# A change to a kernel

A Trainium2 kernel in Tile. Each change is traced through the code before it is run; then its result is given, and at the end why.

## The inputs

From the reference program:

~~~python
kernel_name = 'mk_hybrid_d1_jaxref_r8_64bb93'
~~~

The reference program's inputs, by name, type and shape:

~~~text
L0_attn_a_x: float32 [8, 512, 128]
L0_attn_a_Wq: float32 [128, 128]
L0_attn_a_Wk: float32 [128, 128]
L0_attn_a_Wv: float32 [128, 128]
L0_attn_a_Wb: float32 [16, 128]
L0_attn_a_Wo: float32 [128, 128]
L0_attn_a_conv_q: float32 [128, 4]
L0_attn_a_conv_k: float32 [128, 4]
L0_attn_a_conv_v: float32 [128, 4]
L0_attn_a_o_norm_w: float32 [8]
L0_attn_b_Wq: float32 [128, 128]
L0_attn_b_Wk: float32 [128, 128]
L0_attn_b_Wv: float32 [128, 128]
L0_attn_b_Wo: float32 [128, 128]
L0_attn_b_bo: float32 [128]
L0_ffn_Wg: float32 [128, 8]
L0_ffn_W1: float32 [8, 128, 256]
L0_ffn_W2: float32 [8, 256, 128]
~~~

## The kernel

This version passes the check below. Parts that the changes do not touch are left out, as marked.

~~~python
import math
import re
from contextlib import ExitStack
import concourse.bass as bass
import concourse.tile as tile
from concourse import mybir
from concourse.masks import make_identity
from concourse._compat import with_exitstack
F32 = mybir.dt.float32
BF16 = mybir.dt.bfloat16
I32 = mybir.dt.int32
AF = mybir.ActivationFunctionType
ALU = mybir.AluOpType
AX = mybir.AxisListType
PSUM = bass.MemoryType.PSUM
DRAM = bass.MemoryType.DRAM
P = 128
NH = 16
HD = 8
NB = 8
CH = 64
HB = 4
NE = 8
NF = 256
V1 = HD + 1
TK = 4
SUB = 4
LANES = 4
LEAD = 4
ROWS = 8
AHEAD_BY = 3
GENERAL = 5
SETS = 3
BUSY = 0.7
TAPS_ON = ("DVE", "DVE", "DVE")
TURNED = 1
QUERIES_ON_POOL = ()
ELU_ON_POOL = ()
CORRECTED_ON_POOL = tuple(range(8))
TAPS_ON_PE = 4
SUMS_ON_POOL = ()
PREPARED_ON_POOL = ()
VALUES_ON_POOL = ()
ADDED_ON_PE = ()
AHEAD_OF = 0
PLANS = 4
LANDS = 3.4
PASSES = (
# ... lines 49 to 51 left out
FAVOURED = {
    ("b", 1): -9, ("b", 2): -10, ("b", 4): 13, ("b", 5): -9, ("b", 6): 201, ("b", 7): -13, ("b", 7.5): 9,
    ("beside",): -2, ("f", 3): -4, ("f", 4): 27, ("f", 5): 4, ("f", 6): -3, ("f", 7): 34, ("f", 7.5): -5,
    ("g", 0): 9, ("g", 2): 13, ("g", 3): 32, ("g", 4): -4, ("g", 7): 2, ("outputs",): 17, ("prepare", 2): 3,
    ("prepare", 4): 6, ("prepare", 6): -1, ("recur", 3): -80, ("recur", 5): -11, ("recur", 7): -90,
}
HALVED = (7,)
LN_EPS = 1e-5
ATT_A_EPS = 1e-6
ATT_B_EPS = 1e-5
TABLES = ("exp", "silu", "sqrt")
TABLE_OF = {AF.Exp: "exp", AF.Tanh: "exp", AF.Silu: "silu", AF.Sqrt: "sqrt"}
def snapped(us):
    return math.floor(us * 1e6 + 0.5) / 1e6
class Event:
    at = None
    causes = ()
class Stream:
    def __init__(self, state, key, part, steps):
        self.state, self.key, self.part, self.steps = state, key, part, steps
        self.on = None
        self.done = self.spawned = 0
class Weaver:
    def __init__(self, chains, favoured, ahead=0.0):
        self.chains, self.favoured, self.ahead = chains, favoured, ahead
        self.clock = {}
        self.table = None
        self.stream = Stream(None, (), None, None)
        self.now, self.on, self.lag = 0.0, None, 0.0
        self.since, self.causes = 0.0, []
        self.live = []
        self.steps = []
        self.waiting = None
    def took(self, engine, us, lag=0.1, table=None, lands=0.0):
        start = max(self.clock.get(engine, 0.0), self.now if engine == self.on else self.seen())
        if table and table != self.table:
            self.table = table
            start += 1.3
        start = snapped(start)
        self.clock[engine] = start + us
        step = self.stream.key, self.stream.done
        self.steps.append((engine, us, table, self.waited(engine), step, start))
        self.stream.done += 1
        self.now, self.on, self.lag = start + us + lands, engine, lag
        self.since, self.causes = self.now, [(len(self.steps) - 1, lands, lag, engine)]
    def waited(self, engine=None):
        moved = self.now - self.since
        return [(i, us + moved + (0.0 if on == engine else lag)) for i, us, lag, on in self.causes]
    def seen(self):
        return self.now + self.lag
    def goes_on(self, at):
        if at > self.seen():
            self.now, self.on, self.lag = at, None, 0.0
# ... lines 105 to 112 left out
        for i, us, lag, on in self.causes + [(i, us, 0.0, None) for i, us in causes]:
# ... lines 114 to 117 left out
    def state(self):
        return self.now, self.on, self.lag, self.since, self.causes
    def spawn(self, steps, part=None):
        ended = Event()
        def run():
            yield from steps
            ended.at, ended.causes = self.seen(), self.waited()
        of = self.stream
        self.live.append(Stream(self.state(), (of.key, of.spawned), part or of.part, run()))
        of.spawned += 1
        return ended
    def run(self):
        def start(s):
            at, was_on, lag = s.state[:3]
            if isinstance(s.on, Event):
                return max(at + lag, s.on.at)
            engine = "ACT" if s.on in TABLES else s.on
            at = max(at + (lag if was_on != engine else 0.0), self.clock.get(engine, 0.0))
            return at + (1.3 if s.on in TABLES and s.on != self.table else 0.0)
        def order(s):
            behind = self.chains.get((s.key, s.done), 0.0) + self.favoured.get(s.part, 0)
            return -behind, starts[s]
        while self.live:
# ... lines 141 to 144 left out
            one = min((s for s in able if starts[s] <= soon), key=order)
            if one.on == "PE" and self.waiting:
                self.waiting(starts[one] - self.clock.get("PE", 0.0))
            self.stream = one
# ... lines 149 to 158 left out
    def behind(self):
        length = [step[1] for step in self.steps]
        for n in range(len(length) - 1, -1, -1):
            for i, us in self.steps[n][3]:
                length[i] = max(length[i], self.steps[i][1] + us + length[n])
        return {step[4]: us for step, us in zip(self.steps, length)}
# ... lines 165 to 170 left out
        free = dict.fromkeys(self.clock, end)
# ... lines 172 to 185 left out
class Slots:
    def __init__(self, weaver, pool, shape, key, n, held=None):
        self.weaver, self.pool, self.shape, self.key, self.held = weaver, pool, shape, key, held
        self.free = [(0.0, i) for i in range(n)]
        self.freed = Event()
        self.causes = {i: () for i in range(n)}
        self.taken = {}
    def take(self, name):
        while not self.free:
            yield self.freed
        at, i = min(self.free)
        self.free.remove((at, i))
        self.weaver.joins(at, self.causes[i])
        if self.held:
            t = self.held[i]
        else:
            t = self.pool.tile(self.shape, F32, tag=f"{self.key}{i}", name=f"{self.key}_{name}")
        self.taken[id(t)] = t, i
        return t
    def give(self, t):
        _, i = self.taken.pop(id(t))
        self.free.append((self.weaver.seen(), i))
        self.causes[i] = self.freed.causes = self.weaver.waited()
        self.freed.at = self.weaver.seen()
        self.freed = Event()
class Shape:
    def __init__(self, shape):
        self.shape = tuple(shape)
    def __getitem__(self, index):
        index = index if isinstance(index, tuple) else (index,)
        kept = [
            len(range(*i.indices(n))) if isinstance(i, slice) else 1
            for i, n in zip(index, self.shape) if not isinstance(i, int)
        ]
        return Shape(kept + list(self.shape[len(index) :]))
    def rearrange(self, pattern, **sizes):
        old, new = (
            [part.strip("()").split() for part in re.findall(r"\(.*?\)|\w+", side)]
            for side in pattern.split("->")
        )
        for parts, n in zip(old, self.shape):
            known = math.prod(sizes[p] for p in parts if p in sizes)
            sizes.update({p: n // known for p in parts if p not in sizes})
        return Shape(math.prod(sizes[p] for p in parts) for parts in new)
    def unsqueeze(self, at):
        return Shape(self.shape[:at] + (1,) + self.shape[at:])
    def to_broadcast(self, shape):
        return Shape(shape)
class Quiet:
    def tile(self, shape, *args, **kw):
        return Shape(shape)
    def value_load(self, *args, **kw):
        return 0
    def __getattr__(self, name):
        return self
    def __call__(self, *args, **kw):
        return self
    def __enter__(self):
        return self
    def __exit__(self, *args):
        pass
class Timed:
    def __init__(self, weaver, engine, key):
        self.weaver, self.engine, self.key = weaver, engine, key
    def __getattr__(self, op):
        call = getattr(self.engine, op)
        def issue(*args, **kw):
            r = call(*args, **kw)
            self.weaver.took(*duration(self.key, op, args, kw))
            return r
        return issue
def free_size(ap):
    n = 1
    for d in ap.shape[1:]:
        n *= d
    return n
# ... lines 262 to 296 left out
        for _ in range(n):
# ... lines 298 to 318 left out
):
    nc = tc.nc
    B, T, D = x.shape
    NCH = T // CH
    ND = NH * HD
    const = ctx.enter_context(tc.tile_pool(name="const", bufs=1))
    dram = ctx.enter_context(tc.tile_pool(name="dram", bufs=2, space=DRAM))
    xp = ctx.enter_context(tc.tile_pool(name="xp", bufs=LEAD + 2))
    work = ctx.enter_context(tc.tile_pool(name="work", bufs=1))
    small = ctx.enter_context(tc.tile_pool(name="small", bufs=1))
    pair = ctx.enter_context(tc.tile_pool(name="pair", bufs=2))
    slots = ctx.enter_context(tc.tile_pool(name="slots", bufs=1))
    ps = ctx.enter_context(tc.tile_pool(name="ps", bufs=1, space=PSUM))
    factors = ps.tile([P, 2, 2, SUB, TK, HD], F32, name="factors")
    spawn = weaver.spawn
    pe = Timed(weaver, nc.tensor, "PE")
# ... lines 335 to 339 left out
    ones = const.tile([P, P], BF16, name="ones")
    nc.vector.memset(ones, 1.0)
    wa = const.tile([P, 3 * D + NH], F32, name="wa")
    nc.sync.dma_start(wa, a_wT)
    cw = const.tile([P, 3, 4], F32, name="cw")
    nc.scalar.dma_start(cw, a_conv)
    woa = const.tile([P, D], F32, name="woa")
    nc.scalar.dma_start(woa, a_woT)
    onw = const.tile([P, 1], F32, name="onw")
    nc.scalar.dma_start(onw, a_onorm)
    wg = const.tile([P, NE + 1], F32, name="wg")
    nc.scalar.dma_start(wg[:, 0:NE], f_wg)
    nc.vector.memset(wg[:, NE:], -(float(D) ** -1.5))
    resident = [const.tile([P, 2 * NF], F32, name=f"resident_{e}") for e in range(NE)]
    wb = const.tile([P, 3 * D], F32, name="wb")
    wob = const.tile([P, D], F32, name="wob")
    bob = const.tile([P, D], F32, name="bob")
    ident = const.tile([P, P], F32, name="ident")
    make_identity(nc, ident)
    centre = const.tile([P, P], F32, name="centre")
    nc.vector.tensor_scalar(centre, ident, 1.0 / D, None, ALU.subtract)
    squares = const.tile([P, D], BF16, name="squares")
    nc.vector.tensor_scalar(woa, woa, onw, None, ALU.mult)
    tri = const.tile([P, P], F32, name="tri")
# ... lines 364 to 368 left out
    hmask = const.tile([P, ND + NH], F32, name="hmask")
# ... lines 370 to 380 left out
    rank = const.tile([P, HB, NE], F32, name="rank")
    for e in range(NE):
        nc.vector.memset(rank[:, :, e : e + 1], float(NE - e))
    mhalf = const.tile([P, HB], F32, name="mhalf")
    nc.gpsimd.memset(mhalf, -0.5)
    wc = [resident[NE - 3 + s].rearrange("p (k d) -> p k d", k=4) for s in range(3)]
    late = const.tile([P, NB, 3], F32, name="late")
    nc.gpsimd.memset(late, 0.0)
    halo = const.tile([P, 3, NB, 3], F32, name="halo")
    nc.gpsimd.memset(halo, 0.0)
    sbd = const.tile([P, NB, ND + NH], F32, name="sbd")
    v1s = [const.tile([P, ND + NH], F32, name=f"v1_{i}") for i in range(3)]
    for i in range(3):
        nc.gpsimd.memset(v1s[i][:, ND:], 1.0)
    def held_in(n, shape, key, pool_=slots):
        return Slots(weaver, pool_, shape, key, n)
    banks = held_in(GENERAL, [P, 512], "s", ps)
    long_banks = held_in(7 - GENERAL, [P, 512], "y", ps)
    ys = held_in(4, [P, NB, CH], "y")
    cvs = held_in(2, [P, NB, CH + 3], "cv")
# ... lines 401 to 452 left out
    def centred(w, n, name):
        pt = yield from banks.take(f"cw_{name}")
        yield "PE"
        pe.matmul(pt[:, 0:n], centre, w, start=True, stop=True)
        yield "ACT"
        act.copy(w, pt[:, 0:n])
        banks.give(pt)
    xts = {}
    done = {}
    def fired(*key):
        return done.setdefault(key, Event())
    def fire(*key):
        fired(*key).at, fired(*key).causes = weaver.seen(), weaver.waited()
    def all_of(events):
        for e in events:
            yield e
    def layer_norm(xt, name, tag):
        mean = small.tile([P, HB], F32, tag="mean" + tag, name=f"mean_{name}")
# ... lines 471 to 476 left out
        ss = small.tile([P, HB], F32, tag="ss" + tag, name=f"ss_{name}")
# ... lines 478 to 483 left out
        rs = small.tile([P, 2, HB], F32, tag="rs" + tag, name=f"rs_{name}")
# ... lines 485 to 490 left out
        xn = work.tile([P, HB, D], F32, tag="xn" + tag, name=f"xn_{name}")
# ... lines 492 to 498 left out
    def inverse_deviation(xt, mean, name, tag):
        nb = xt.shape[1]
        ss = small.tile([P, HB], F32, tag="ss" + tag, name=f"ss_{name}")[:, 0:nb]
        for j in range(nb):
            yield "ACT"
            act.activation(
                squares, xt[:, j, :], AF.Square, bias=mean[:, j : j + 1], scale=float(D) ** -0.5,
                accum_out=ss[:, j : j + 1],
            )
        rs = small.tile([P, HB], F32, tag="rs" + tag, name=f"rs_{name}")[:, 0:nb]
        yield "POOL"
        pool.tensor_scalar(rs, ss, LN_EPS, None, ALU.add)
        pool.tensor_tensor(rs, rs, mhalf[:, 0:nb], ALU.pow)
        weaver.took("POOL", 0.8)
        return rs
    def transposed(src, dst, name, n=None):
        n = n or src.shape[1]
        pt = yield from banks.take(f"pt_{name}")
        yield "PE"
        for j in range(n):
            pe.transpose(pt[:, j * P : (j + 1) * P], src[:, j, :], ident)
        yield "ACT"
        act.copy(dst[:, 0 : n * P], pt[:, 0 : n * P])
        banks.give(pt)
    def in_units(dram, c, i):
        return dram[:, c * CH : (c + 1) * CH, :].rearrange("(j i) t d -> i t j d", i=2)[i]
    NS = CH // TK
    ready = {}
    def prepare(c):
        n = f"a{c}"
        scr = dram.tile([3, NB, NH * HD, CH], F32, tag="scr", name=f"scr_{c}")
        scb = dram.tile([NB, NH, CH], F32, tag="scb", name=f"scb_{c}")
        scn = dram.tile([3, NB, NH, CH], F32, tag="scn", name=f"scn_{c}")
        xt = xp.tile([P, HB, D], F32, tag="x", name=f"x_{n}")
# ... lines 533 to 537 left out
        xnT = work.tile([P, NB, CH + 3], F32, tag="xnTa", name=f"xnT_{n}")
# ... lines 539 to 550 left out
        y_of, of = {}, {}
        def taken():
            if c >= AHEAD_BY:
                yield fired("delta", c - AHEAD_BY)
            if c > 0:
                yield fired("backed", c - 1)
            of["qk"] = pair.tile([P, 2, HD, CH], F32, tag="qk", name=f"qk_{c}", bufs=1)
            of["vv"] = pair.tile([P, HD, CH], F32, tag="vv", name=f"vv_{c}", bufs=1)
            of["be"] = pair.tile([P, CH], F32, tag="be", name=f"be_{c}", bufs=1)
            of["kq"] = pair.tile([P, 2, CH, HD], F32, tag="kq", name=f"kq_{c}", bufs=AHEAD_BY)
            of["sq"] = [
                pair.tile([P, CH, HD], F32, tag=f"t8{s}", name=f"sq_{c}_{s}", bufs=1) for s in range(2)
            ]
            of["nrm"] = pair.tile([P, 2, CH], F32, tag="nrm", name=f"nrm_{c}", bufs=AHEAD_BY)
            of["qks"] = pair.tile([P, TK, NS], F32, tag="qk0", name=f"qk0_{c}", bufs=AHEAD_BY)
            fire("room", c)
        room = spawn(taken())
        def over_heads(src, to, i):
            pb = yield from banks.take(f"pn_{n}_{i}")
            bt = yield from ys.take(f"nt_{n}_{i}")
            yield "PE"
            pe.matmul(pb[:NH, :], hmask[:, ND:], src, start=True, stop=True)
            fire("over heads", c, i)
            yield "ACT"
            act.copy(bt[:NH], pb[:NH, :].rearrange("p (b t) -> p b t", b=NB))
            banks.give(pb)
            yield "SP"
            sp.dma_start(scn[i].rearrange("b h t -> h b t"), bt[:NH])
            ys.give(bt)
            yield "SP"
            sp.dma_start(to, scn[i].rearrange("b h t -> (b h) t"))
        def norms_of(s, y):
            yield fired("room", c)
            flat = of["sq"][s].rearrange("p t d -> p (t d)")
            yield "ACT"
            act.activation(flat, y.rearrange("p b t -> p (b t)"), AF.Square)
            fire("squared", c, s)
            nrm = of["nrm"]
            yield from over_heads(flat, nrm[:, s], s)
            yield "DVE"
            dve.tensor_scalar(nrm[:, s], nrm[:, s], ATT_A_EPS * ATT_A_EPS, None, ALU.max)
            fire("norms", c, s)
        def q_by_k():
# ... lines 594 to 596 left out
            pq = pair.tile([P, CH, HD], F32, tag="t80", name=f"pq_{c}", bufs=1)
# ... lines 598 to 600 left out
            for to, i, j in ((0, 0, 0), (1, 1, 1), (2, 1, 0), (3, 2, 3)):
                yield "POOL"
                pool.tensor_tensor(by_step[:, :, to], yq[:, :, :, i], yk[:, :, :, j], ALU.mult)
            ys.give(y_of[0])
            ys.give(y_of[1])
            fire("y free", c)
            yield from over_heads(flat, of["qks"].rearrange("p i s -> p (i s)"), 2)
        def beta():
            pb = yield from banks.take(f"pb_{n}")
            if c > 0:
                yield fired("y free", c - 1)
            bt = yield from ys.take(f"bt_{n}")
            yield "PE"
            pe.matmul(pb[:NH, :], wa[:, 3 * D :], xnT[:, :, 3:], start=True, stop=True)
            fire("projected", c, 3)
            yield "exp"
            act.activation(
                bt[:NH], pb[:NH, :].rearrange("p (b t) -> p b t", b=NB), AF.Tanh, scale=0.5
            )
            banks.give(pb)
            yield "SP"
            sp.dma_start(scb.rearrange("b h t -> h b t"), bt[:NH])
            ys.give(bt)
            yield fired("room", c)
            yield "SP"
            sp.dma_start(of["be"], scb.rearrange("b h t -> (b h) t"))
        def convolved(s):
            if c < TAPS_ON_PE:
                yield tapped[0]
                pp = yield from banks.take(f"pp_{n}_{s}")
                for k in range(4):
                    yield "PE"
                    pe.matmul(
                        pp, wc[s][:, k, :], xnT[:, :, k : k + CH], start=(k == 0), stop=(k == 3)
                    )
                fire("projected", c, s)
                if c > 0:
                    yield fired("y free", c - 1)
                y = yield from ys.take(f"{n}_{s}")
                yield "silu"
                act.activation(y, pp.rearrange("p (b t) -> p b t", b=NB), AF.Silu)
                banks.give(pp)
            else:
                if c == TAPS_ON_PE > 0:
                    ph = yield from banks.take(f"pl_{n}_{s}")
                    yield "PE"
                    pe.matmul(ph[:, 0 : 3 * NB], wa[:, s * D : (s + 1) * D], late, start=True, stop=True)
                    yield "ACT"
                    act.copy(halo[:, s].rearrange("p b t -> p (b t)"), ph[:, 0 : 3 * NB])
                    banks.give(ph)
                pp = yield from banks.take(f"pp_{n}_{s}")
                yield "PE"
                pe.matmul(pp, wa[:, s * D : (s + 1) * D], xnT[:, :, 3:], start=True, stop=True)
                fire("projected", c, s)
                pp3 = pp.rearrange("p (b t) -> p b t", b=NB)
                if c > TAPS_ON_PE:
                    yield fired("halo", c - 1, s)
                cv = yield from cvs.take(f"{n}_{s}")
                yield "POOL"
                pool.tensor_copy(cv[:, :, 0:3], halo[:, s])
                yield "ACT"
                act.copy(cv[:, :, 3:], pp3)
                if c > 0:
                    yield fired("y free", c - 1)
                y = yield from ys.take(f"{n}_{s}")
                yield "ACT"
                act.mul(y, pp3, cw[:, s, 3:4])
                banks.give(pp)
                on = TAPS_ON[s]
                for k in range(3):
                    if on == "DVE":
                        yield "DVE"
                        dve.scalar_tensor_tensor(
                            y, cv[:, :, k : k + CH], cw[:, s, k : k + 1], y, ALU.mult, ALU.add
                        )
                    else:
                        tap = yield from ys.take(f"tap_{n}_{s}_{k}")
                        yield "ACT"
                        act.mul(tap, cv[:, :, k : k + CH], cw[:, s, k : k + 1])
                        yield "POOL"
                        pool.tensor_tensor(y, y, tap, ALU.add)
                        ys.give(tap)
                yield "POOL"
                pool.tensor_copy(halo[:, s], cv[:, :, CH:])
                fire("halo", c, s)
                cvs.give(cv)
                yield "silu"
                act.activation(y, y, AF.Silu)
# ... lines 689 to 707 left out
        def back():
            yield landed[0]
            yield fired("norms", c, 1)
            nrm, be, vv, qks, kq = (of[k] for k in ("nrm", "be", "vv", "qks", "kq"))
            qn, kn = kq[:, 0], kq[:, 1]
            rk = pair.tile([P, CH], F32, tag="rk", name=f"rk_{c}", bufs=1)
            yield "sqrt"
            act.activation(rk, nrm[:, 1], AF.Sqrt, scale=4.0)
            yield "DVE"
            dve.reciprocal(rk, rk)
            br = pair.tile([P, CH], F32, tag="br", name=f"br_{c}", bufs=1)
            yield landed[2]
            yield "DVE"
            dve.scalar_tensor_tensor(br, be, 1.0, rk, ALU.add, ALU.mult)
            dve.scalar_tensor_tensor(rk, br, -2.0, rk, ALU.mult, ALU.mult)
            yield "DVE"
            W = pair.tile([P, CH, 2 * HD], F32, tag="W", name=f"W_{c}", bufs=AHEAD_BY)
            dve.tensor_tensor(W[:, :, 0:HD], kn, rk.unsqueeze(2).to_broadcast([P, CH, HD]), ALU.mult)
            yield landed[1]
            yield "POOL" if c in VALUES_ON_POOL else "DVE"
            (pool if c in VALUES_ON_POOL else dve).tensor_tensor(
                W[:, :, HD:].rearrange("p t m -> p m t"), vv,
                br.unsqueeze(1).to_broadcast([P, HD, CH]), ALU.mult,
            )
            steps = "p (s i) d -> p s i d"
            W4, k4, q4 = (t.rearrange(steps, i=TK) for t in (W, kn, qn))
            W2, k2 = (t.rearrange(steps, i=2) for t in (W, kn))
            NP = CH // 2
            spare = pair.tile([P, CH, HD], F32, tag="spare", name=f"spare_{c}", bufs=1)
            w01 = spare.rearrange("p t d -> p (t d)").rearrange("p (s d) -> p s d", s=NP)
            pr = spare[:, 0:NP]
            kk = pair.tile([P, CH], F32, tag="kk", name=f"kk_{c}", bufs=1)
            yield "DVE"
            dve.tensor_tensor(pr, W2[:, :, 1, 0:HD], k2[:, :, 0, :], ALU.mult)
            yield "DVE"
            dve.tensor_reduce(kk[:, 0:NP], pr, AX.X, ALU.add)
            yield "DVE"
            dve.tensor_tensor(
# ... lines 746 to 757 left out
            yield "DVE"
            dve.tensor_reduce(kk2, pr, AX.X, ALU.add)
            taken = spare.rearrange("p (s i w) d -> p s i (w d)", i=2, w=2)
            for j in range(2):
                yield "POOL" if c in PREPARED_ON_POOL else "DVE"
                (pool if c in PREPARED_ON_POOL else dve).tensor_tensor(
                    taken, W4[:, :, j, :].unsqueeze(2).to_broadcast([P, NS, 2, 2 * HD]),
                    kk2[:, :, :, j].unsqueeze(3).to_broadcast([P, NS, 2, 2 * HD]), ALU.mult,
                )
                yield "DVE"
                dve.tensor_tensor(W4[:, :, 2:4, :], W4[:, :, 2:4, :], taken, ALU.add)
            yield landed[3]
            ready[c] = W4, k4, q4, nrm, qks
            fire("ready", c)
            yield products
# ... lines 773 to 787 left out
                def centring():
                    yield from centred(wg[:, 0:NE], NE, "wg")
                    yield fired("wb")
                    yield from centred(wb, 3 * D, "wb")
                    for e in range(NE):
                        yield fired("expert", e)
                        yield from centred(resident[e][:, 0:NF], NF, f"w1_{e}")
                    fire("resident")
                spawn(centring())
    oTs = {}
    def projections(c, g, Wp, knp):
        pj = yield from pjs.take(f"{c}_{g}")
        kt = yield from kts.take(f"{c}_{g}")
        Wk = factors[:, g % 2, 0]
        def values():
            yield "ACT"
            act.copy(Wk, Wp[:, g * SUB : (g + 1) * SUB, :, 0:HD])
            yield "ACT"
            act.copy(pj[:, :, :, :, HD], Wp[:, g * SUB : (g + 1) * SUB, :, HD:])
            yield "ACT"
            act.copy(kt.rearrange("p s d i -> p s i d"), knp[:, g * SUB : (g + 1) * SUB])
        return pj, Wk, kt, spawn(values(), ("values",))
    def beside(slot, S):
        yield "ACT"
        act.copy(slot, S)
    def recurring():
        after = yield from sts.take("0_0")
        nc.vector.memset(after[:, 0], 0.0)
        for c in range(NCH):
# ... lines 817 to 822 left out
            o = pair.tile([P, CH, HD], F32, tag="o", name=f"o_{c}")
# ... lines 824 to 826 left out
            for g in range(NS // SUB):
# ... lines 828 to 840 left out
                for s in range(SUB):
                    S = st[:, s]
# ... lines 843 to 866 left out
                pjs.give(pj)
                def outputs(
                    st=st, c=c, g=g, s0=s0, op=op, qnp=qnp, vns=vns, vg=vg,
                    copied=None if last else after
                ):
                    def keep():
                        weaver.goes_on(weaver.now + 2.0)
                        if c > 0:
                            yield fired("vn", c - 1)
                        if not vns:
                            vns.append(pair.tile([P, NS, TK, HD], F32, tag="vn", name=f"vn_{c}", bufs=1))
                        yield "ACT"
                        act.copy(vns[0][:, s0 : s0 + SUB], vg)
# ... lines 880 to 914 left out
    def ending(c, vns, o, op, nrm, qk, summed):
# ... lines 916 to 921 left out
        oc = pair.tile([P, NS, TK, HD], F32, tag="so", name=f"oc_{c}", bufs=1)
        dve, on = (pool, "POOL") if c in CORRECTED_ON_POOL else (dve_, "DVE")
# ... lines 924 to 936 left out
        so = pair.tile([P, CH, HD], F32, tag="so", name=f"so_{c}", bufs=1)
# ... lines 938 to 940 left out
        rms = pair.tile([P, CH], F32, tag="rms", name=f"rms_{c}", bufs=1)
        yield "DVE"
        dve.tensor_reduce(rms, so, AX.X, ALU.add)
        dve.scalar_tensor_tensor(rms, nrm[:, 0], ATT_A_EPS * HD * HD, rms, ALU.mult, ALU.add)
        yield "sqrt"
        act.activation(rms, rms, AF.Sqrt, scale=1.0 / HD)
        yield "DVE"
        dve.reciprocal(rms, rms)
        on = pair.tile([P, HD, CH], F32, tag="so", name=f"on_{c}", bufs=1)
        dve.tensor_tensor(
            on.rearrange("p m t -> p t m"), o, rms.unsqueeze(2).to_broadcast([P, CH, HD]), ALU.mult
        )
        if c >= 2:
            yield fired("added", c - 2)
        sco = dram.tile([NB, NH * HD, CH], F32, tag="sco", name=f"sco_{c}")
        yield "SP"
        sp.dma_start(sco.rearrange("b (h m) t -> (b h) m t", m=HD), on)
        oT = work.tile([P, NB, CH], F32, tag="oT", name=f"oT_{c}", bufs=2)
        yield "SP"
# ... lines 960 to 962 left out
    def all_experts(xt, xnT, wk, hots, name, tag, m_):
        nb = xt.shape[1]
        cb = small.tile([P, HB, NE], F32, tag="base" + tag, name=f"cb_{name}")[:, 0:nb]
        yield "DVE"
        dve.tensor_tensor(
            hots, hots, wk.unsqueeze(3).to_broadcast([P, 2, nb, NE]), ALU.mult
        )
        dve.tensor_tensor(
            cb, hots[:, 0], hots[:, 1], ALU.add
        )
        scaled = {}
        scw = dram.tile([NE, HB * P], F32, tag="scw", name=f"scw_{name}")
        def spread():
            pt = yield from banks.take(f"pw_{name}")
            yield "PE"
            pe.transpose(pt[0 : nb * NE, 0:P], cb.rearrange("p b e -> p (b e)"), ident)
            cT = small.tile([HB * NE, P], F32, tag="cT", name=f"cT_{name}", bufs=2)[0 : nb * NE]
            yield "ACT"
            act.copy(cT, pt[0 : nb * NE, 0:P])
            banks.give(pt)
            yield "SP"
            for b in range(nb):
                sp.dma_start(
                    scw[:, b * P : (b + 1) * P], cT[b * NE : (b + 1) * NE]
                )
                last = weaver.now
                weaver.now -= LANDS
            weaver.now = last
# ... lines 991 to 1012 left out
        py = yield from long_banks.take(f"py_{name}")
        summed = None
        for i in range(2 * NE):
# ... lines 1016 to 1022 left out
            if f == 1:
                wts.give(scaled[e])
                if e + 4 < NE:
                    turned[e + 4] = spawn(expert(e + 4))
            def second(i=i, e=e, f=f, ph=ph, hT=hT, before=summed):
                yield "ACT"
                act.activation(hT[:, 0 : nb * P], ph[:, 0 : nb * P], AF.Relu)
                banks.give(ph)
                if before:
                    yield before
                yield "PE"
                pe.matmul(
                    py[:, 0 : nb * P], resident[e][:, NF + f * D : NF + (f + 1) * D], hT[:, 0 : nb * P],
                    start=(i == 0), stop=(i == 2 * NE - 1),
                )
                hTs.give(hT)
# ... lines 1039 to 1053 left out
    def moe(xt, name, tag):
        nb = xt.shape[1]
        xnT_ = yield from xns.take(f"xnT_{name}")
        xnT = xnT_.rearrange("p b d -> p (b d)")
# ... lines 1058 to 1060 left out
        m_ = ms[own]
        pl = yield from long_banks.take(f"pl_{name}")
        yield "PE"
        for j in range(nb):
            pe.matmul(
                pl[:, j * (NE + 1) : (j + 1) * (NE + 1)], xnT[:, j * P : (j + 1) * P], wg,
                start=True, stop=True,
            )
        shape = [P, nb, NE]
        def tl(key):
            return small.tile([P, HB, NE], F32, tag=key + tag, name=f"{key}_{name}")[:, 0:nb]
        def row(key):
            return small.tile([P, HB], F32, tag=key + tag, name=f"{key}_{name}")[:, 0:nb]
        def over_experts(r):
            return r.unsqueeze(2).to_broadcast(shape)
        lg = pl[:, 0 : nb * (NE + 1)].rearrange("p (b e) -> p b e", b=nb)[:, :, 0:NE]
        mean = small.tile([P, HB], F32, tag="mean" + tag, name=f"mean_{name}")[:, 0:nb]
# ... lines 1078 to 1080 left out
        def deviation(tag=tag):
            scales["rs"] = yield from inverse_deviation(xt, mean, name, tag)
        scaling = spawn(deviation())
        hots = small.tile([P, 2, HB, NE], F32, tag="hots" + tag, name=f"hots_{name}")[:, :, 0:nb]
        def first_of_largest(p, k):
            m, hot = row(f"m{k}"), hots[:, k]
            yield "DVE"
            dve.tensor_reduce(m, p, AX.X, ALU.max)
            dve.tensor_tensor(hot, p, over_experts(m), ALU.is_ge)
            dve.tensor_tensor(hot, hot, rank[:, 0:nb], ALU.mult)
            r = row(f"r{k}")
            yield "DVE"
            dve.tensor_reduce(r, hot, AX.X, ALU.max)
            dve.tensor_tensor(hot, hot, over_experts(r), ALU.is_equal)
            return m
        m1 = yield from first_of_largest(lg, 0)
        lg2 = tl("lg2")
        yield "DVE"
        dve.scalar_tensor_tensor(lg2, hots[:, 0], -3.0e38, lg, ALU.mult, ALU.add)
        m2 = yield from first_of_largest(lg2, 1)
        yield fired("resident")
        wk = small.tile([P, 2, HB], F32, tag="wk" + tag, name=f"wk_{name}")[:, :, 0:nb]
        def relative():
            p2 = row("p2")
            yield "DVE"
            dve.tensor_tensor(p2, m2, m1, ALU.subtract)
            yield scaling
            rs = scales["rs"]
            yield "DVE"
            dve.tensor_tensor(p2, p2, rs, ALU.mult)
            yield "exp"
            act.activation(p2, p2, AF.Exp)
            yield "DVE"
            dve.scalar_tensor_tensor(wk[:, 0], p2, 1.0, p2, ALU.add, ALU.max)
            dve.reciprocal(wk[:, 0], wk[:, 0])
            dve.tensor_tensor(wk[:, 1], p2, wk[:, 0], ALU.mult)
            dve.tensor_tensor(wk, wk, rs.unsqueeze(1).to_broadcast([P, 2, nb]), ALU.mult)
        yield from relative()
        long_banks.give(pl)
        yield from all_experts(xt, xnT_, wk, hots, name, tag, m_)
        sets.give(own)
    def add_projected(xt, lhsT, w, name):
        nb = xt.shape[1]
        po = yield from banks.take(f"po_{name}")
        yield "PE"
        whole = name in ADDED_ON_PE
        rows = xt.rearrange("p b d -> p (b d)")
        if whole:
            pe.matmul(po[:, 0 : nb * D], ident, rows, start=True, stop=False)
        start = not whole
        for j in range(nb):
            pe.matmul(
                po[:, j * D : (j + 1) * D], lhsT[:, j], w, start=start, stop=start or j + 1 == nb
            )
        if whole:
            yield "ACT"
            act.copy(rows, po[:, 0 : nb * D])
        else:
            yield "DVE"
            dve.tensor_tensor(rows, rows, po[:, 0 : nb * D], ALU.add)
        banks.give(po)
    def attend(c, lo, i, xnT, rs, nrs, att):
        j = lo + i
        n, at = f"b{c}_{j}", i
        if c > 0:
            yield fired("state", c - 1, j)
        ph = yield from phs.take(n)
        v1 = yield from vs.take(n)
        mn = yield from mns.take(n)
        pp = yield from banks.take(f"pp_{n}")
# ... lines 1151 to 1158 left out
        act.activation(mn, mn, AF.Exp, scale=-1.0)
# ... lines 1160 to 1200 left out
        def by_q_itself():
            pk = yield from banks.take(f"pk_{n}")
            yield "PE"
            pe.matmul(pk[:, 0:D], tri, ph[:, D:], start=True, stop=True)
            yield "DVE"
            dve.tensor_tensor(qs[:, 1024:], pk[:, 0:D], ph[:, 0:D], ALU.mult)
            banks.give(pk)
        def turn():
            yield from transposed(ph.rearrange("p (i d) -> p i d", i=2), qT, f"q_{n}", 1)
        both = [spawn(by_q(g)) for g in range(2)]
# ... lines 1211 to 1233 left out
        sums = nd if c == 0 else pS
# ... lines 1235 to 1246 left out
        def keep():
            if c + 1 < NCH:
                sb = sbd[:, 2 * j : 2 * j + 2, :]
                for i in range(2):
                    rows = slice(i * CH, (i + 1) * CH)
                    pu = yield from banks.take(f"pu_{n}_{i}")
                    yield "PE"
                    pe.matmul(
                        pu[:, 0 : ND + NH], ph[rows, D:], v1[rows], start=True, stop=(c == 0)
                    )
                    if c > 0:
                        pe.matmul(pu[:, 0 : ND + NH], ident, sb[:, i], start=False, stop=True)
                    yield "DVE"
                    dve.tensor_tensor(sb[:, i], pu[:, 0 : ND + NH], hmask, ALU.mult)
                    banks.give(pu)
                fire("state", c, j)
            phs.give(ph)
            vs.give(v1)
        spawn(keep())
    def rows_of(c):
        return (0, HB // 2) if c in HALVED else (0,)
    def linear_attention(c, lo, xt, tag):
        nb = xt.shape[1]
# ... lines 1270 to 1272 left out
        xnT_ = yield from xns.take(f"xnT_{n}")
        xnT = xnT_.rearrange("p b d -> p (b d)")
# ... lines 1275 to 1281 left out
        mean = small.tile([P, HB], F32, tag="mean" + tag, name=f"mean_{n}")[:, 0:nb]
# ... lines 1283 to 1285 left out
        rs = yield from inverse_deviation(xt, mean, n, tag)
        nrs = small.tile([P, HB], F32, tag="nrs" + tag, name=f"nrs_{n}")[:, 0:nb]
# ... lines 1288 to 1293 left out
        yield from all_of([spawn(attend(c, lo, j, xnT, rs, nrs, att)) for j in range(nb)])
# ... lines 1295 to 1315 left out
        xt = xts[c][:, lo : lo + nb]
# ... lines 1317 to 1327 left out
    def keep_busy(gap):
        if gap < 0.6 or not banks.free:
            return
        at, i = min(banks.free)
        gap -= max(0.0, at - weaver.clock.get("PE", 0.0))
        n = int(BUSY * gap / 0.22)
        if n > 0:
            banks.free.remove((at, i))
            pt = ps.tile([P, 4, P], F32, tag=f"s{i}", name="busy")
# ... lines 1337 to 1352 left out
_OUTS = [((8, 512, 128), "float32")]
def kernel(**inputs):
# ... lines 1355 to 1361 left out
    laid = {
# ... lines 1363 to 1366 left out
        "a_onorm": _np.tile(g[a + "o_norm_w"], NH)[:, None],
# ... lines 1368 to 1376 left out
    for name, v in laid.items():
        v = _np.ascontiguousarray(v)
        arrays[f"in_{name}_dram"] = v
        args.append(nc.dram_tensor(f"in_{name}_dram", v.shape, _mybir.dt.from_np(v.dtype), kind="ExternalInput").ap())
    for i, (shape, dtype) in enumerate(_OUTS):
        dt = _mybir.dt.from_np(_np.dtype(dtype))
        args.append(nc.dram_tensor(f"out_{i}_dram", shape, dt, kind="ExternalOutput").ap())
# ... lines 1384 to 1388 left out
~~~

## The check

Each version is built for the chip and then run in the instruction-level simulator with its race detector on. The run must end, and the outputs must be finite and agree with the reference within bounds. A version can fail by a data race, a semaphore race, a deadlock, NaN or inf, wrong values, a read of memory that it has not written, or a refusal by the build. The simulator fills memory that was never written with NaN and refuses most reads of bytes that still belong to an earlier tile. Tile gives a tile its slot at its first write; tiles of one tag take their slots in the order in which the code first writes them, while other ready work may be reordered; a deadlock over slots is found when the kernel is built.

## Change 1, to the kernel above

~~~diff
--- before.py
+++ after.py
@@ -32,15 +32,12 @@
 GENERAL = 5
 SETS = 3
 BUSY = 0.7
-TAPS_ON = ("DVE", "DVE", "DVE")
 TURNED = 1
 QUERIES_ON_POOL = ()
 ELU_ON_POOL = ()
-CORRECTED_ON_POOL = tuple(range(8))
+CORRECTED_ON_POOL = ()
 TAPS_ON_PE = 4
 SUMS_ON_POOL = ()
-PREPARED_ON_POOL = ()
-VALUES_ON_POOL = ()
 ADDED_ON_PE = ()
 AHEAD_OF = 0
 PLANS = 4
@@ -50,10 +47,17 @@
     (35, 0.1, {}),
 )
 FAVOURED = {
-    ("b", 1): -9, ("b", 2): -10, ("b", 4): 13, ("b", 5): -9, ("b", 6): 201, ("b", 7): -13, ("b", 7.5): 9,
-    ("beside",): -2, ("f", 3): -4, ("f", 4): 27, ("f", 5): 4, ("f", 6): -3, ("f", 7): 34, ("f", 7.5): -5,
-    ("g", 0): 9, ("g", 2): 13, ("g", 3): 32, ("g", 4): -4, ("g", 7): 2, ("outputs",): 17, ("prepare", 2): 3,
-    ("prepare", 4): 6, ("prepare", 6): -1, ("recur", 3): -80, ("recur", 5): -11, ("recur", 7): -90,
+    ("b", 0): 365, ("b", 3): 20, ("b", 4): 25, ("b", 5): -8, ("b", 6): -10, ("b", 7): -22, ("b", 7.5): 10,
+    ("beside",): -5,
+    ("ending",): 4,
+    ("f", 0): -43, ("f", 1): 17, ("f", 2): -3, ("f", 3): -3, ("f", 4): -3, ("f", 5): 15, ("f", 6): 309, ("f",
+    7): -32, ("f", 7.5): 29,
+    ("g", 0): -5, ("g", 3): -13, ("g", 4): -37, ("g", 5): -2, ("g", 6): -15, ("g", 7): 321, ("g", 7.5): 170,
+    ("prepare", 0): -5, ("prepare", 1): -2, ("prepare", 2): -22, ("prepare", 3): 10, ("prepare", 5): -6,
+    ("prepare", 7): -10,
+    ("recur", 0): 105, ("recur", 1): 98, ("recur", 2): -19, ("recur", 3): -7, ("recur", 4): 10, ("recur", 5):
+    -47, ("recur", 6): 15, ("recur", 7): -28,
+    ("values",): 14,
 }
 HALVED = (7,)
 LN_EPS = 1e-5
@@ -566,8 +570,8 @@
             fire("room", c)
         room = spawn(taken())
         def over_heads(src, to, i):
+            bt = yield from ys.take(f"nt_{n}_{i}")
             pb = yield from banks.take(f"pn_{n}_{i}")
-            bt = yield from ys.take(f"nt_{n}_{i}")
             yield "PE"
             pe.matmul(pb[:NH, :], hmask[:, ND:], src, start=True, stop=True)
             fire("over heads", c, i)
@@ -606,10 +610,10 @@
             fire("y free", c)
             yield from over_heads(flat, of["qks"].rearrange("p i s -> p (i s)"), 2)
         def beta():
-            pb = yield from banks.take(f"pb_{n}")
             if c > 0:
                 yield fired("y free", c - 1)
             bt = yield from ys.take(f"bt_{n}")
+            pb = yield from banks.take(f"pb_{n}")
             yield "PE"
             pe.matmul(pb[:NH, :], wa[:, 3 * D :], xnT[:, :, 3:], start=True, stop=True)
             fire("projected", c, 3)
@@ -627,6 +631,9 @@
         def convolved(s):
             if c < TAPS_ON_PE:
                 yield tapped[0]
+                if c > 0:
+                    yield fired("y free", c - 1)
+                y = yield from ys.take(f"{n}_{s}")
                 pp = yield from banks.take(f"pp_{n}_{s}")
                 for k in range(4):
                     yield "PE"
@@ -634,9 +641,6 @@
                         pp, wc[s][:, k, :], xnT[:, :, k : k + CH], start=(k == 0), stop=(k == 3)
                     )
                 fire("projected", c, s)
-                if c > 0:
-                    yield fired("y free", c - 1)
-                y = yield from ys.take(f"{n}_{s}")
                 yield "silu"
                 act.activation(y, pp.rearrange("p (b t) -> p b t", b=NB), AF.Silu)
                 banks.give(pp)
@@ -648,44 +652,35 @@
                     yield "ACT"
                     act.copy(halo[:, s].rearrange("p b t -> p (b t)"), ph[:, 0 : 3 * NB])
                     banks.give(ph)
+                if c > 0:
+                    yield fired("y free", c - 1)
+                y = yield from ys.take(f"{n}_{s}")
+                if c > TAPS_ON_PE:
+                    yield fired("halo", c - 1, s)
+                cv = yield from cvs.take(f"{n}_{s}")
                 pp = yield from banks.take(f"pp_{n}_{s}")
                 yield "PE"
                 pe.matmul(pp, wa[:, s * D : (s + 1) * D], xnT[:, :, 3:], start=True, stop=True)
                 fire("projected", c, s)
                 pp3 = pp.rearrange("p (b t) -> p b t", b=NB)
-                if c > TAPS_ON_PE:
-                    yield fired("halo", c - 1, s)
-                cv = yield from cvs.take(f"{n}_{s}")
                 yield "POOL"
                 pool.tensor_copy(cv[:, :, 0:3], halo[:, s])
                 yield "ACT"
                 act.copy(cv[:, :, 3:], pp3)
-                if c > 0:
-                    yield fired("y free", c - 1)
-                y = yield from ys.take(f"{n}_{s}")
                 yield "ACT"
-                act.mul(y, pp3, cw[:, s, 3:4])
-                banks.give(pp)
-                on = TAPS_ON[s]
+                act.mul(pp3, pp3, cw[:, s, 3:4])
                 for k in range(3):
-                    if on == "DVE":
-                        yield "DVE"
-                        dve.scalar_tensor_tensor(
-                            y, cv[:, :, k : k + CH], cw[:, s, k : k + 1], y, ALU.mult, ALU.add
-                        )
-                    else:
-                        tap = yield from ys.take(f"tap_{n}_{s}_{k}")
-                        yield "ACT"
-                        act.mul(tap, cv[:, :, k : k + CH], cw[:, s, k : k + 1])
-                        yield "POOL"
-                        pool.tensor_tensor(y, y, tap, ALU.add)
-                        ys.give(tap)
+                    yield "DVE"
+                    dve.scalar_tensor_tensor(
+                        pp3, cv[:, :, k : k + CH], cw[:, s, k : k + 1], pp3, ALU.mult, ALU.add
+                    )
                 yield "POOL"
                 pool.tensor_copy(halo[:, s], cv[:, :, CH:])
                 fire("halo", c, s)
                 cvs.give(cv)
                 yield "silu"
-                act.activation(y, y, AF.Silu)
+                act.activation(y, pp3, AF.Silu)
+                banks.give(pp)
             yield "SP"
             sp.dma_start(scr[s].rearrange("b c t -> c b t"), y)
             if s < 2:
@@ -710,22 +705,25 @@
             yield fired("norms", c, 1)
             nrm, be, vv, qks, kq = (of[k] for k in ("nrm", "be", "vv", "qks", "kq"))
             qn, kn = kq[:, 0], kq[:, 1]
-            rk = pair.tile([P, CH], F32, tag="rk", name=f"rk_{c}", bufs=1)
+            near = yield from banks.take(f"near_{n}")
+            ri, rk, br, kk = (near[:, i * CH : (i + 1) * CH] for i in range(4))
+            bs = pair.tile([P, CH], F32, tag="bs", name=f"bs_{c}", bufs=1)
             yield "sqrt"
-            act.activation(rk, nrm[:, 1], AF.Sqrt, scale=4.0)
-            yield "DVE"
-            dve.reciprocal(rk, rk)
-            br = pair.tile([P, CH], F32, tag="br", name=f"br_{c}", bufs=1)
+            act.activation(ri, nrm[:, 1], AF.Sqrt, scale=4.0)
+            yield "DVE"
+            dve.reciprocal(ri, ri)
             yield landed[2]
             yield "DVE"
-            dve.scalar_tensor_tensor(br, be, 1.0, rk, ALU.add, ALU.mult)
-            dve.scalar_tensor_tensor(rk, br, -2.0, rk, ALU.mult, ALU.mult)
+            dve.scalar_tensor_tensor(bs, be, 1.0, ri, ALU.add, ALU.mult)
+            dve.scalar_tensor_tensor(rk, bs, -2.0, ri, ALU.mult, ALU.mult)
+            yield "ACT"
+            act.copy(br, bs)
             yield "DVE"
             W = pair.tile([P, CH, 2 * HD], F32, tag="W", name=f"W_{c}", bufs=AHEAD_BY)
             dve.tensor_tensor(W[:, :, 0:HD], kn, rk.unsqueeze(2).to_broadcast([P, CH, HD]), ALU.mult)
             yield landed[1]
-            yield "POOL" if c in VALUES_ON_POOL else "DVE"
-            (pool if c in VALUES_ON_POOL else dve).tensor_tensor(
+            yield "DVE"
+            dve.tensor_tensor(
                 W[:, :, HD:].rearrange("p t m -> p m t"), vv,
                 br.unsqueeze(1).to_broadcast([P, HD, CH]), ALU.mult,
             )
@@ -736,7 +734,6 @@
             spare = pair.tile([P, CH, HD], F32, tag="spare", name=f"spare_{c}", bufs=1)
             w01 = spare.rearrange("p t d -> p (t d)").rearrange("p (s d) -> p s d", s=NP)
             pr = spare[:, 0:NP]
-            kk = pair.tile([P, CH], F32, tag="kk", name=f"kk_{c}", bufs=1)
             yield "DVE"
             dve.tensor_tensor(pr, W2[:, :, 1, 0:HD], k2[:, :, 0, :], ALU.mult)
             yield "DVE"
@@ -759,13 +756,14 @@
             dve.tensor_reduce(kk2, pr, AX.X, ALU.add)
             taken = spare.rearrange("p (s i w) d -> p s i (w d)", i=2, w=2)
             for j in range(2):
-                yield "POOL" if c in PREPARED_ON_POOL else "DVE"
-                (pool if c in PREPARED_ON_POOL else dve).tensor_tensor(
+                yield "DVE"
+                dve.tensor_tensor(
                     taken, W4[:, :, j, :].unsqueeze(2).to_broadcast([P, NS, 2, 2 * HD]),
                     kk2[:, :, :, j].unsqueeze(3).to_broadcast([P, NS, 2, 2 * HD]), ALU.mult,
                 )
                 yield "DVE"
                 dve.tensor_tensor(W4[:, :, 2:4, :], W4[:, :, 2:4, :], taken, ALU.add)
+            banks.give(near)
             yield landed[3]
             ready[c] = W4, k4, q4, nrm, qks
             fire("ready", c)
@@ -938,7 +936,8 @@
         dve = dve_
         yield "ACT"
         act.activation(so, o, AF.Square)
-        rms = pair.tile([P, CH], F32, tag="rms", name=f"rms_{c}", bufs=1)
+        near = yield from banks.take(f"rms_{c}")
+        rms = near[:, 0:CH]
         yield "DVE"
         dve.tensor_reduce(rms, so, AX.X, ALU.add)
         dve.scalar_tensor_tensor(rms, nrm[:, 0], ATT_A_EPS * HD * HD, rms, ALU.mult, ALU.add)
@@ -950,6 +949,7 @@
         dve.tensor_tensor(
             on.rearrange("p m t -> p t m"), o, rms.unsqueeze(2).to_broadcast([P, CH, HD]), ALU.mult
         )
+        banks.give(near)
         if c >= 2:
             yield fired("added", c - 2)
         sco = dram.tile([NB, NH * HD, CH], F32, tag="sco", name=f"sco_{c}")
@@ -960,16 +960,8 @@
         sp.dma_start(oT, sco.rearrange("b c t -> c b t"))
         oTs[c] = oT.rearrange("p (j i) t -> p j (i t)", i=2)
         fire("delta", c)
-    def all_experts(xt, xnT, wk, hots, name, tag, m_):
+    def all_experts(xt, xnT, cb, name, m_):
         nb = xt.shape[1]
-        cb = small.tile([P, HB, NE], F32, tag="base" + tag, name=f"cb_{name}")[:, 0:nb]
-        yield "DVE"
-        dve.tensor_tensor(
-            hots, hots, wk.unsqueeze(3).to_broadcast([P, 2, nb, NE]), ALU.mult
-        )
-        dve.tensor_tensor(
-            cb, hots[:, 0], hots[:, 1], ALU.add
-        )
         scaled = {}
         scw = dram.tile([NE, HB * P], F32, tag="scw", name=f"scw_{name}")
         def spread():
@@ -1067,8 +1059,13 @@
                 start=True, stop=True,
             )
         shape = [P, nb, NE]
-        def tl(key):
-            return small.tile([P, HB, NE], F32, tag=key + tag, name=f"{key}_{name}")[:, 0:nb]
+        used = [HB * (NE + 1)]
+        def near(*sizes):
+            n = math.prod(sizes)
+            used[0] += n
+            t = pl[:, used[0] - n : used[0]]
+            names = " ".join("abc"[: len(sizes)])
+            return t.rearrange(f"p ({names}) -> p {names}", **dict(zip("abc", sizes))) if len(sizes) > 1 else t
         def row(key):
             return small.tile([P, HB], F32, tag=key + tag, name=f"{key}_{name}")[:, 0:nb]
         def over_experts(r):
@@ -1082,42 +1079,50 @@
             scales["rs"] = yield from inverse_deviation(xt, mean, name, tag)
         scaling = spawn(deviation())
         hots = small.tile([P, 2, HB, NE], F32, tag="hots" + tag, name=f"hots_{name}")[:, :, 0:nb]
+        marked = near(nb, NE)
         def first_of_largest(p, k):
-            m, hot = row(f"m{k}"), hots[:, k]
+            m = near(nb) if k else row(f"m{k}")
             yield "DVE"
             dve.tensor_reduce(m, p, AX.X, ALU.max)
-            dve.tensor_tensor(hot, p, over_experts(m), ALU.is_ge)
-            dve.tensor_tensor(hot, hot, rank[:, 0:nb], ALU.mult)
+            dve.tensor_tensor(marked, p, over_experts(m), ALU.is_ge)
+            dve.tensor_tensor(marked, marked, rank[:, 0:nb], ALU.mult)
             r = row(f"r{k}")
             yield "DVE"
-            dve.tensor_reduce(r, hot, AX.X, ALU.max)
-            dve.tensor_tensor(hot, hot, over_experts(r), ALU.is_equal)
+            dve.tensor_reduce(r, marked, AX.X, ALU.max)
+            dve.tensor_tensor(hots[:, k], marked, over_experts(r), ALU.is_equal)
             return m
         m1 = yield from first_of_largest(lg, 0)
-        lg2 = tl("lg2")
+        lg2 = small.tile([P, HB, NE], F32, tag="lg2" + tag, name=f"lg2_{name}")[:, 0:nb]
         yield "DVE"
         dve.scalar_tensor_tensor(lg2, hots[:, 0], -3.0e38, lg, ALU.mult, ALU.add)
         m2 = yield from first_of_largest(lg2, 1)
         yield fired("resident")
-        wk = small.tile([P, 2, HB], F32, tag="wk" + tag, name=f"wk_{name}")[:, :, 0:nb]
+        wk = near(2, nb)
         def relative():
-            p2 = row("p2")
-            yield "DVE"
-            dve.tensor_tensor(p2, m2, m1, ALU.subtract)
+            apart, p2 = near(nb), row("p2")
+            yield "DVE"
+            dve.tensor_tensor(apart, m2, m1, ALU.subtract)
             yield scaling
             rs = scales["rs"]
             yield "DVE"
-            dve.tensor_tensor(p2, p2, rs, ALU.mult)
+            dve.tensor_tensor(apart, apart, rs, ALU.mult)
             yield "exp"
-            act.activation(p2, p2, AF.Exp)
-            yield "DVE"
-            dve.scalar_tensor_tensor(wk[:, 0], p2, 1.0, p2, ALU.add, ALU.max)
+            act.activation(p2, apart, AF.Exp)
+            yield "DVE"
+            dve.tensor_scalar(wk[:, 0], p2, 1.0, None, ALU.add)
             dve.reciprocal(wk[:, 0], wk[:, 0])
             dve.tensor_tensor(wk[:, 1], p2, wk[:, 0], ALU.mult)
             dve.tensor_tensor(wk, wk, rs.unsqueeze(1).to_broadcast([P, 2, nb]), ALU.mult)
         yield from relative()
+        cb = small.tile([P, HB, NE], F32, tag="base" + tag, name=f"cb_{name}")[:, 0:nb]
+        yield "DVE"
+        weighed = near(2, nb, NE)
+        dve.tensor_tensor(
+            weighed, hots, wk.unsqueeze(3).to_broadcast([P, 2, nb, NE]), ALU.mult
+        )
+        dve.tensor_reduce(cb, weighed.rearrange("p k b e -> p b e k"), AX.X, ALU.add)
         long_banks.give(pl)
-        yield from all_experts(xt, xnT_, wk, hots, name, tag, m_)
+        yield from all_experts(xt, xnT_, cb, name, m_)
         sets.give(own)
     def add_projected(xt, lhsT, w, name):
         nb = xt.shape[1]
@@ -1247,18 +1252,23 @@
         def keep():
             if c + 1 < NCH:
                 sb = sbd[:, 2 * j : 2 * j + 2, :]
+                pus = []
+                for i in range(2):
+                    pu = yield from banks.take(f"pu_{n}_{i}")
+                    pus.append(pu)
+                yield "PE"
                 for i in range(2):
                     rows = slice(i * CH, (i + 1) * CH)
-                    pu = yield from banks.take(f"pu_{n}_{i}")
-                    yield "PE"
                     pe.matmul(
-                        pu[:, 0 : ND + NH], ph[rows, D:], v1[rows], start=True, stop=(c == 0)
+                        pus[i][:, 0 : ND + NH], ph[rows, D:], v1[rows], start=True, stop=(c == 0)
                     )
-                    if c > 0:
-                        pe.matmul(pu[:, 0 : ND + NH], ident, sb[:, i], start=False, stop=True)
+                if c > 0:
+                    for i in range(2):
+                        pe.matmul(pus[i][:, 0 : ND + NH], ident, sb[:, i], start=False, stop=True)
+                for i in range(2):
                     yield "DVE"
-                    dve.tensor_tensor(sb[:, i], pu[:, 0 : ND + NH], hmask, ALU.mult)
-                    banks.give(pu)
+                    dve.tensor_tensor(sb[:, i], pus[i][:, 0 : ND + NH], hmask, ALU.mult)
+                    banks.give(pus[i])
                 fire("state", c, j)
             phs.give(ph)
             vs.give(v1)
~~~

### Trace

1. Hunks in order.
- Constants: `TAPS_ON`, `PREPARED_ON_POOL`, `VALUES_ON_POOL` go; `CORRECTED_ON_POOL = ()`; `FAVOURED` changes issue order.
- `over_heads`, `beta`, PE branch of `convolved`: the `ys` slot is taken before the bank.
- DVE branch of `convolved`: taps accumulate in `pp3` (PSUM) instead of `y`; `banks.give(pp)` moves after Silu.
- `back`: `ri, rk, br, kk` become four 64-column slices of bank `near`; new SBUF tile `bs`; `banks.give(near)` at the end.
- `ending`: `rms` moves to `near[:, 0:CH]` in PSUM.
- `all_experts`: receives `cb`, loses the weighting.
- `moe`: `marked`, `m2`, `wk`, `apart`, `weighed` are carved from `pl`.
- `keep`: both `pu` banks are taken first, matmuls grouped.

2. The rule under test. The Trainium skill, "PSUM — Partial Sum Buffer", allows a VectorE instruction at most one tensor input from PSUM; with two, the second reads as zeros and the chip reports nothing. Pointer scalars do not count. It also restricts VectorE and ScalarE writes into PSUM to 4-byte dtypes and bars GpSimd. All new PSUM views are F32.

3. `convolved`, c = 4..7 (T = 512, NCH = 8, TAPS_ON_PE = 4). The matmul fills all 512 columns of `pp`. `act.copy(cv[:, :, 3:], pp3)` precedes `act.mul(pp3, pp3, cw[:, s, 3:4])`. Could the scaling land before the copy reads? Both name `pp`, and Tile tracks the write-after-read on it. Each tap `scalar_tensor_tensor(pp3, cv[...], cw[...], pp3, ...)` has `cv` in SBUF, `cw` as pointer scalar and `pp3` as the single PSUM input. k = 0 reads `cv` columns 0..63, k = 2 reads 2..65, within 67. The two Pool copies touch only `cv` and `halo`. Silu writes `y` whole before the DMA to `scr[s]`. Sum of taps is unchanged; the removed Pool branch never ran.

4. `back`. Columns: `ri` 0..63, `rk` 64..127, `br` 128..191, `kk` 192..255.
- Sqrt writes `ri` from `nrm`; `reciprocal(ri, ri)` has one input.
- `bs = (be + 1) * ri`: one PSUM input. `rk = (bs * -2) * ri`: `bs` SBUF, `ri` PSUM. Values match the old `br` and `rk`.
- `act.copy(br, bs)` writes `br` before the `vv * br` product. ACT on `br` beside DVE on `rk` share a bank, but they lie in one tile, where Tile serializes same-bank pairs of two engines.
- `kn * rk`, `vv * br`: one PSUM input each.
- `tensor_reduce(kk[:, 0:NP], pr, ...)` writes 32 columns; `W4 * kk2` has `kk2` as its only possible PSUM input, on DVE now unconditionally.
Lines 746 to 757, which read `kk`, are left out.

5. `ending`. `tensor_reduce(rms, so, ...)` writes all 64 columns first. `scalar_tensor_tensor(rms, nrm[:, 0], const, rms, ...)`: `nrm` SBUF, `rms` PSUM. Sqrt in place on ACT, reciprocal, then `o * rms` with `o` from `pair`. Before this block stands `dve = dve_`, so these run on VectorE; with `CORRECTED_ON_POOL = ()` the earlier choice is DVE as well. `banks.give(near)` follows the last read.

6. `moe` offsets, nb = 4. `used` starts at 4 × 9 = 36, just past the logits in 0..35. `marked` 36..67, `m2` 68..71, `wk` 72..79, `apart` 80..83, `weighed` 84..147; all below 512. For nb = 2 (`HALVED`): logits 0..17, `marked` 36..51, `m2` 52..53, `wk` 54..57, `apart` 58..59, `weighed` 60..91. No overlap in either case.

7. `first_of_largest`, operand by operand.
- k = 0: `p = lg` (PSUM), `m = row("m0")` (SBUF). `is_ge` has one PSUM input and writes `marked`.
- k = 1: `p = lg2` (SBUF), `m = near(nb)` (PSUM). Again one. The `if k` keeps the pair `lg`, `m` out of PSUM together.
- `marked * rank`, and `is_equal(marked, r)` with `r = row(...)`: one each. `hots[:, k]` is written here before `lg2` reads `hots[:, 0]`.
- `lg2 = hots[:, 0] * -3e38 + lg`: one PSUM input.
Does k = 1 overwrite `marked` too early? Its last k = 0 reader is the `is_equal`, a tracked read of `pl`.

8. `relative` and weighting. `apart = m2 - m1`: PSUM and SBUF. `apart * rs`: `rs` is a `small` tile, so the Pool code in `inverse_deviation` stays in SBUF. Exp reads `apart`, writes `p2` in SBUF. The old `max(p2 + 1, p2)` equals `p2 + 1`, which `tensor_scalar` now gives. `p2 * wk[:, 0]`, `wk * rs`, `hots * wk`: one PSUM input each. `tensor_reduce(cb, weighed.rearrange("p k b e -> p b e k"), AX.X, ALU.add)` folds k, giving the old `hots[:, 0] + hots[:, 1]`. `long_banks.give(pl)` follows it, and `all_experts` takes `py` afterwards. No matmul touches `pl` after the logits, so the written-bits play no part. Lines 1078 to 1080 and the uses of `tag` or `tl` in hidden lines are left out.

9. Matmuls on recycled banks. DVE and ACT leave data in `near` and `pp`. Every printed group opens with `start=True`, which overwrites the columns it writes; readers take those columns only.

10. `keep`. i = 0 reads partitions 0..63, i = 1 reads 64..127: different row tiles, now adjacent on PE. Do they share a bank? `pus[0]` and `pus[1]` come from two `take` calls with no `give` between, hence two tags and two banks. A sharper question: for c > 0 the full-row `ident` matmul into `pus[0]` now follows the i = 1 matmul, and the one into `pus[1]` follows that. The Trainium skill, "TensorE: Matmul & The Clock Gate", states that matmuls start and end in program order, and no two partial row tiles write one bank. Each bank sees one `start=True`, then one accumulate, so no group clears another's bits. 136 columns fit. DVE rewrites `sb[:, i]` after the matmul that reads it, a tracked dependency.

11. Slots. GENERAL = 5 banks. New holds across waits: `back` keeps `near` over `landed[2]` and `landed[1]`; `keep` holds one bank while asking for a second. Can the five be exhausted in a cycle? `over_heads`, `beta` and `convolved` now take `ys`, `cvs` and the `halo` and `y free` events before the bank, so they hold no bank while waiting. `backed` and the `bufs=1` tags limit `back` to one chunk at a time by the printed wait in `taken`. Up to three `keep` streams could each hold one bank while `back` holds another, waiting on a producer that needs a bank. `take` yields only when none is free, so that state needs separate scarce moments together. Whether it arises depends on `run`, the definition of `landed` and the durations, left out in whole or in part. `ending` takes its bank and gives it with only engine yields between. SBUF use shrinks: `rk`, `br`, `kk`, `rms` leave, `bs` arrives.

12. Weighing. No printed instruction has two PSUM tensor inputs, a Pool access to PSUM, or a read before its write. Remaining possibilities, none shown: bank exhaustion under the new `FAVOURED` order, then hidden readers of `kk`. The riskiest new access is the adjacent row-tile matmuls in `keep`, closed by `pu = yield from banks.take(f"pu_{n}_{i}")` taken twice before either is given. The version is expected to pass.

Verdict before the run: it passes the check (chance of passing: 73 in 100).

### Result

The version passed the check.

## Why change 1 passed

A near version failed with a data race:

~~~text
PsumBankConflict: PSUM bank conflict (core 0): PE WRITE(s_pu_b0_2_2234) and the earlier PE WRITE(s_pu_b0_2_2234) both use PSUM bank 5, partitions 0-31, and nothing orders them: the earlier instruction is PE instruction #935 and engine PE is only synchronized with PE instructions through #932. PSUM collision: two Tensor Engine matmuls from different row tiles (stationary operands at SBUF partitions 0 and 64, tiling mode 64x128) write the same PSUM bank quadrant (partitions 0-127 and 0-127) without ordering. The PE array runs different row tiles of one tiling mode concurrently; on trn2 this is NRT error 1004 (PSUM_COLLISION) at 4 or more fp32 columns per matmul and silently wrong sums at 1-2 c [cut]
~~~

From that version to this one:

~~~diff
--- before.py
+++ after.py
@@ -1253,17 +1253,21 @@
             if c + 1 < NCH:
                 sb = sbd[:, 2 * j : 2 * j + 2, :]
-                pu = yield from banks.take(f"pu_{n}")
-                pu2 = pu[:, 0 : 2 * (ND + NH)].rearrange("p (i e) -> p i e", i=2)
+                pus = []
+                for i in range(2):
+                    pu = yield from banks.take(f"pu_{n}_{i}")
+                    pus.append(pu)
                 yield "PE"
                 for i in range(2):
                     rows = slice(i * CH, (i + 1) * CH)
-                    pe.matmul(pu2[:, i], ph[rows, D:], v1[rows], start=True, stop=(c == 0))
+                    pe.matmul(
+                        pus[i][:, 0 : ND + NH], ph[rows, D:], v1[rows], start=True, stop=(c == 0)
+                    )
                 if c > 0:
-                    pe.matmul(pu2, ident, sb, start=False, stop=True)
-                yield "DVE"
-                dve.tensor_tensor(
-                    sb, pu2, hmask.unsqueeze(1).to_broadcast([P, 2, ND + NH]), ALU.mult
-                )
-                banks.give(pu)
+                    for i in range(2):
+                        pe.matmul(pus[i][:, 0 : ND + NH], ident, sb[:, i], start=False, stop=True)
+                for i in range(2):
+                    yield "DVE"
+                    dve.tensor_tensor(sb[:, i], pus[i][:, 0 : ND + NH], hmask, ALU.mult)
+                    banks.give(pus[i])
                 fire("state", c, j)
             phs.give(ph)
~~~

The most fragile place is `keep`. The change groups the matmuls so that `ph[rows, D:]` for i = 0 (partitions 0..63) and i = 1 (partitions 64..127) are adjacent on PE. The Trainium skill, "PSUM — Partial Sum Buffer", states that different row tiles may not write one bank at the same time and that software must keep them apart.

The near version took one bank, `banks.take(f"pu_{n}")`, and viewed 2 × 144 = 288 columns of it as `pu2`. The message names that tile twice, `s_pu_b0_2_2234`, in bank 5, with stationary operands at partitions 0 and 64: the two trips of `pe.matmul(pu2[:, i], ph[rows, D:], v1[rows], ...)`. Disjoint columns did not help. Message and skill page agree: status 1004 from 4 fp32 columns, here 144.

This version runs `pu = yield from banks.take(f"pu_{n}_{i}")` twice before any `banks.give(pus[i])`. `take` removes the slot from `free`, so the two tiles carry different tags and lie in different banks. Each bank gets one `start=True` and, for c > 0, one full-row accumulate. In the near version the second `start=True` would also have cleared the first group's bits (not run: the message is for chunk 0). The chip itself was not run.

The trace in hindsight. The forecast was right. Step 10 decided it, naming the adjacent row tiles and the two `take` calls with no `give` between. One number is false: the 136 columns of step 10 are `ND + NH` = 16 × 8 + 16 = 144, which still fit the 512 of a bank, so its conclusion stands. The offsets of step 6 recount correctly. Step 10's appeal to program order is needed only for the `ident` matmuls, which write the same banks as the partial ones and passed the check. The message shows that order alone does not separate two row tiles of one tiling mode, and for those the bank split carries the case. Steps 4, 8 and 11 rested on left-out lines, and step 11 read `backed` without its `fire` printed. The pass settles, for the check, the doubts over bank exhaustion with five banks and the hidden readers of `kk`.

To carry over. When a change makes matmuls of one tiling mode whose operands start at different partitions (here 0 and 64) and whose outputs share partitions adjacent on TensorE, and nothing orders them, check that each writes its own PSUM tile, taken while the other is still held; disjoint columns of one bank are not enough.
